# A change to a kernel

A Trainium2 kernel in Tile for eight cores. Each change is traced through the code before it is run; then its result is given, and at the end why.

## The inputs

From the reference program:

~~~python
kernel_name = 'mk_xattn_ffn_d1_seqx_r4_145707'
~~~

The reference program's inputs, by name, type and shape, before any split over the cores:

~~~text
x: bfloat16 [4, 512, 512]
ctx_2048: bfloat16 [4, 512, 512]
L0_ffn_attn_norm_w: bfloat16 [512]
L0_ffn_q_w: bfloat16 [2048, 512]
L0_ffn_k_w: bfloat16 [512, 512]
L0_ffn_v_w: bfloat16 [512, 512]
L0_ffn_o_w: bfloat16 [512, 2048]
L0_ffn_q_norm_w: bfloat16 [128]
L0_ffn_k_norm_w: bfloat16 [128]
L0_ffn_ffn_norm_w: bfloat16 [512]
L0_ffn_gate_w: bfloat16 [8, 512]
L0_ffn_wg: bfloat16 [8, 352, 512]
L0_ffn_wu: bfloat16 [8, 352, 512]
L0_ffn_wd: bfloat16 [8, 512, 352]
~~~

## The kernel

This version passes the check below. Lines that stand in the diff are not repeated here, as marked.

~~~python
# ... lines 1 to 4 stand in the diff
F = mybir.dt.float32
H = mybir.dt.float16
AL = mybir.AluOpType
AF = mybir.ActivationFunctionType
AX = mybir.AxisListType.X
HD = 128
SCALE = 1.0 / float(np.sqrt(128.0))
I32 = mybir.dt.int32
U16 = mybir.dt.uint16
MAGU = float(1.5 * 2 ** 27)
MAGIC = float(1.5 * 2 ** 14)
def input_shard_spec():
    return {
        "x": (("core_a", "core_b"), None, None),
        "ctx_2048": (("core_a", "core_b"), None, None),
    }
def _tables():
    import ml_dtypes
    pos = np.arange(512, dtype=np.float32)
    fr = 1.0 / 1000000.0 ** (np.arange(0, HD, 2, dtype=np.float32) / HD)
    ang = np.outer(pos, fr.astype(np.float32)).astype(np.float32)
    c, s = np.cos(ang), np.sin(ang)
    rope = np.concatenate([c, c, -s, s], axis=1).astype(np.float16)
    neg = -1.0e9
    p = np.arange(128)[:, None]
    k = np.arange(128)[None, :]
    own = np.where(k <= p, 0.0, neg)
    strict = np.where(k < p, 0.0, neg)
    mask = np.stack([np.concatenate([own, strict], 1), np.concatenate([own, own], 1)])
    return rope, mask.astype(ml_dtypes.bfloat16)
def kernel(tc, ins, outs):
    nc = tc.nc
    out = outs[0]
    rope_np, mask_np = _tables()
    rope_d = nc.inline_tensor(rope_np, name="rope_tab")
    mask_d = nc.inline_tensor(mask_np, name="mask_tab")
# ... lines 41 to 86 stand in the diff
        qwT = []
        for i in range(4):
            q_ = big[:, 2048 * i:2048 * i + 2048].rearrange("p (a b) -> p a b", a=4)
            nc.sync.dma_start_transpose(out=q_, in_=W["q_w"][512 * i:512 * i + 512, :])
            qwT.append(q_)
        owT = []
        for i in range(4):
            o_ = cp.tile([128, 4, 512], BF, name=f"owT{i}")
            nc.sync.dma_start_transpose(out=o_[:], in_=W["o_w"][:, 512 * i:512 * i + 512])
            owT.append(o_)
        wgT, wuT, wdT = [], [], []
        for e in range(8):
            g_ = cp.tile([128, 4, 352], BF, name=f"wgT{e}")
            u_ = cp.tile([128, 4, 352], BF, name=f"wuT{e}")
            d_ = cp.tile([128, 3, 512], BF, name=f"wdT{e}")
            nc.sync.dma_start_transpose(out=g_[:], in_=W["wg"][e])
            nc.sync.dma_start_transpose(out=u_[:], in_=W["wu"][e])
            nc.sync.dma_start_transpose(out=d_[:, 0:2, :], in_=W["wd"][e, :, 0:256])
            nc.sync.dma_start_transpose(out=d_[:, 2:3, :], in_=W["wd"][e, :, 224:352])
            wgT.append(g_)
            wuT.append(u_)
            wdT.append(d_)
        idn = cp.tile([128, 128], BF, name="idn")
        make_identity(nc, idn[:])
        idh = cp.tile([128, 128], H, name="idh")
        nc.vector.tensor_copy(idh[:], idn[:])
        ones16 = cp.tile([16, 128], BF, name="ones16")
# ... lines 114 to 122 stand in the diff
        nc.gpsimd.dma_start(out=nw[:, 1, :], in_=W["k_norm_w"][:].unsqueeze(0).to_broadcast([128, 128]))
        rows = cp.tile([16, 128], BF, name="rows")
        nc.gpsimd.dma_start(out=rows[0:4, :], in_=W["attn_norm_w"].rearrange("(a b) -> a b", a=4))
# ... lines 126 to 142 stand in the diff
            nc.vector.tensor_scalar(out=z[:], in0=hi, scalar1=0.25, scalar2=MAGU, op0=AL.add, op1=AL.add)
# ... lines 144 to 192 stand in the diff
            nc.vector.tensor_scalar(out=dq[:], in0=a4[:], scalar1=1e-4, scalar2=1.0 / 448.0, op0=AL.max, op1=AL.mult)
            iv = sm.tile([128, 4], F, name="iv")
# ... lines 195 to 221 stand in the diff
            mv = sm.tile([128, 2], F, name="mvb")
            nc.vector.bn_aggr(out=mv[:], in_=s6[:])
            v2 = sm.tile([128, 2], F, name="v2")
            nc.vector.tensor_scalar(out=v2[:, 0:1], in0=mv[:, 1:2], scalar1=1e-5, scalar2=None, op0=AL.add)
# ... lines 226 to 231 stand in the diff
            nc.vector.scalar_tensor_tensor(out=nb[:], in0=mv[:, 0:1], scalar=-1.0, in1=rs[:, 1:2], op0=AL.mult, op1=AL.mult)
            h = wk.tile([128, 512], H, name="h")
# ... lines 234 to 398 stand in the diff
            nc.vector.tensor_tensor(out=dn[:], in0=v8[:, 0:1], in1=v8[:, 1:2], op=AL.add)
            dn2 = sm.tile([128, 1], F, name="gdn2")
            nc.vector.scalar_tensor_tensor(out=dn2[:], in0=es[:], scalar=1e-9, in1=dn[:], op0=AL.mult, op1=AL.add)
            rd = sm.tile([128, 1], F, name="grd")
            nc.vector.reciprocal(rd[:], dn2[:])
# ... lines 404 to 439 stand in the diff
                cc.remote_dma_broadcast_einops(every[j], mine[j][:], remote_sem=recv, repeat="R p f -> S p R f")
                cc.wait_inc(recv, 16, acquire=[every[j]])
            for b in range(4):
                eng = nc.sync if b % 2 else nc.scalar
                eng.dma_start(
# ... lines 445 to 453 stand in the diff
~~~

## The check

Each version is built for the chip and then run in the instruction-level simulator with its race detector on. The run must end, and the outputs must be finite and agree with the reference within bounds. A version can fail by a data race, a semaphore race, a deadlock, NaN or inf, wrong values, a read of memory that it has not written, or a refusal by the build. The simulator fills memory that was never written with NaN and refuses most reads of bytes that still belong to an earlier tile. Tile gives a tile its slot at its first write; tiles of one tag take their slots in the order in which the code first writes them, while other ready work may be reordered; a deadlock over slots is found when the kernel is built.

## Change 1, to the kernel above

~~~diff
--- before.py
+++ after.py
@@ -1,4 +1,5 @@
 import numpy as np
+from contextlib import ExitStack
 from concourse import mybir, bass
 from concourse.masks import make_identity
 BF = mybir.dt.bfloat16
@@ -41,46 +42,67 @@
     x_d, ctx_d = ins["x"], ins["ctx_2048"]
     W = {k[len("L0_ffn_"):]: v for k, v in ins.items() if k.startswith("L0_ffn_")}
     par = nc.scalar.partition_id() % 2
-    from contextlib import ExitStack
+    def run(*streams):
+        state = [[list(gens), [], depth, lag, 0] for gens, depth, lag in streams]
+        while any(x[0] or x[1] for x in state):
+            for x in state:
+                q, a, depth, lag, wait = x
+                x[4] = max(0, wait - 1)
+                if q and len(a) < depth and x[4] == 0:
+                    a.append(q.pop(0))
+                    x[4] = lag
+                for gen in list(a):
+                    if next(gen, StopIteration) is StopIteration:
+                        a.remove(gen)
+    held = {"mm": 0, "tp": 0, "acc": 0}
+    banks = {"mm": 4, "tp": 2, "acc": 2}
+    def take(tag, n=1):
+        while held[tag] + n > banks[tag]:
+            yield
+        held[tag] += n
+    def give(tag, n=1):
+        held[tag] -= n
     with ExitStack() as st:
         cp = st.enter_context(tc.sbuf_pool(name="cp", bufs=1))
-        wk = st.enter_context(tc.sbuf_pool(name="wk", bufs=2))
-        sm = st.enter_context(tc.sbuf_pool(name="sm", bufs=4))
+        sm = st.enter_context(tc.sbuf_pool(name="sm", bufs=6))
         ps = st.enter_context(tc.psum_pool(name="ps", bufs=1))
+        est = ExitStack()
+        ep = est.enter_context(tc.sbuf_pool(name="ep", bufs=1))
+        wk = est.enter_context(tc.sbuf_pool(name="wk", bufs=3))
         def mm_tile():
             return ps.tile([128, 512], F, name="mm", tag="mm", bufs=4)
         def tp_tile(dt=H):
             return ps.tile([128, 8, 128], dt, name="tp", tag="tp", bufs=2)
         def acc_tile():
             return ps.tile([128, 512], F, name="acc", tag="acc", bufs=2)
-        xt = cp.tile([128, 4, 512], BF, name="xt")
-        rp = cp.tile([128, 4, 256], H, name="rp")
+        def b4(ap):
+            return ap.unsqueeze(2).to_broadcast([128, 4, 128])
+        def v4(ap):
+            return ap.rearrange("p (a b) -> p a b", a=4)
+        def bt(ap, n):
+            return ap.unsqueeze(1).to_broadcast([128, n, ap.shape[-1]])
+        xt = ep.tile([128, 4, 512], BF, name="xt")
+        rp = ep.tile([128, 4, 256], H, name="rp")
         mk = cp.tile([128, 256], BF, name="mk")
         xv = x_d[0].rearrange("(i two) d -> two i d", two=2)
         rv = rope_d.rearrange("(i two) d -> two i d", two=2)
-        ctxT = cp.tile([128, 4, 512], BF, name="ctxT")
+        ctxT = ep.tile([128, 4, 512], BF, name="ctxT")
         nc.sync.dma_start_transpose(out=ctxT[:], in_=ctx_d[0])
         oth = (par + 1) % 2
-        for t in range(4):
-            sel = par if t % 2 == 0 else oth
-            j = t // 2
-            nc.scalar.dma_start(
-                out=xt[:, t, :].unsqueeze(0).rearrange("o p d -> p o d"),
-                in_=xv[bass.ds(sel, 1), 128 * j:128 * j + 128, :].rearrange("o p d -> p o d"),
-            )
-        for t in range(4):
-            sel = par if t % 2 == 0 else oth
-            j = t // 2
-            nc.scalar.dma_start(
-                out=rp[:, t, :].unsqueeze(0).rearrange("o p d -> p o d"),
-                in_=rv[bass.ds(sel, 1), 128 * j:128 * j + 128, :].rearrange("o p d -> p o d"),
-            )
+        for src, dst in ((xv, xt), (rv, rp)):
+            for t in range(4):
+                sel = par if t % 2 == 0 else oth
+                j = t // 2
+                nc.scalar.dma_start(
+                    out=dst[:, t, :].unsqueeze(0).rearrange("o p d -> p o d"),
+                    in_=src[bass.ds(sel, 1), 128 * j:128 * j + 128, :].rearrange("o p d -> p o d"),
+                )
         nc.scalar.dma_start(
             out=mk[:].unsqueeze(0).rearrange("o p d -> p o d"),
             in_=mask_d[bass.ds(par, 1), :, :].rearrange("o p d -> p o d"),
         )
-        kwT = cp.tile([128, 4, 512], BF, name="kwT")
-        vwT = cp.tile([128, 4, 512], BF, name="vwT")
+        kwT = ep.tile([128, 4, 512], BF, name="kwT")
+        vwT = ep.tile([128, 4, 512], BF, name="vwT")
         nc.sync.dma_start_transpose(out=kwT[:], in_=W["k_w"][:, :])
         nc.sync.dma_start_transpose(out=vwT[:], in_=W["v_w"][:, :])
         big = cp.tile([128, 8192], BF, name="big")
@@ -114,9 +136,10 @@
         nc.vector.memset(ones16[:], 1.0)
         eps5 = cp.tile([128, 1], F, name="eps5")
         nc.vector.memset(eps5[:], 1e-5)
-        eps6 = cp.tile([128, 1], F, name="eps6")
-        nc.vector.memset(eps6[:], 1e-6)
-        nh = cp.tile([128, 16], F, name="nh")
+        eps6 = cp.tile([128, 2], F, name="eps6")
+        nc.vector.memset(eps6[:, 0:1], 1e-6)
+        nc.vector.memset(eps6[:, 1:2], 128e-6)
+        nh = cp.tile([128, 1], F, name="nh")
         nc.vector.memset(nh[:], -0.5)
         nw = cp.tile([128, 2, 128], BF, name="nw")
         nc.gpsimd.dma_start(out=nw[:, 0, :], in_=W["q_norm_w"][:].unsqueeze(0).to_broadcast([128, 128]))
@@ -126,17 +149,8 @@
         nc.gpsimd.dma_start(out=rows[4:8, :], in_=W["ffn_norm_w"].rearrange("(a b) -> a b", a=4))
         gw = cp.tile([8, 512], BF, name="gw")
         nc.gpsimd.dma_start(out=gw[:], in_=W["gate_w"][:, :])
-        def rsqrt(o_, i_, n):
-            nc.gpsimd.tensor_tensor(out=o_, in0=i_, in1=nh[:, 0:n], op=AL.pow)
-        tp = tp_tile(BF)
-        nc.tensor.transpose(tp[:, 0, 0:8], rows[0:8, :], idn[0:8, 0:8])
         ncol = cp.tile([128, 8], F, name="ncol")
-        nc.vector.tensor_copy(ncol[:], tp[:, 0, 0:8])
-        tp = tp_tile(BF)
-        for k in range(4):
-            nc.tensor.transpose(tp[:, k, 0:8], gw[:, 128 * k:128 * k + 128], idn[0:8, 0:8])
         gwT = cp.tile([128, 4, 8], BF, name="gwT")
-        nc.vector.tensor_copy(gwT[:], tp[:, 0:4, 0:8])
         def e4m3(dst, y):
             hi = y.bitcast(U16).rearrange("p (n two) -> p n two", two=2)[:, :, 1]
             z = wk.tile([128, 512], F, name="vd", tag="vd")
@@ -144,49 +158,113 @@
             zi = z[:].bitcast(I32)
             nc.vector.tensor_scalar(out=zi, in0=zi, scalar1=20, scalar2=None, op0=AL.logical_shift_left)
             nc.vector.tensor_scalar(out=dst, in0=z[:], scalar1=MAGIC, scalar2=MAGIC, op0=AL.add, op1=AL.subtract)
-        am = sm.tile([128, 16], BF, name="am", bufs=1)
-        for kb in range(4):
-            nc.vector.tensor_reduce(out=am[:, 4 * kb:4 * kb + 4], in_=ctxT[:, kb, :].rearrange("p (a b) -> p a b", a=4),
-                                    axis=AX, op=AL.max, apply_absolute_value=True)
-        tp = tp_tile(BF)
-        nc.tensor.transpose(tp[0:16, 0, :], am[:], idn[:])
-        amc = sm.tile([16, 1], F, name="amc", bufs=1)
-        nc.vector.tensor_reduce(out=amc[:], in_=tp[0:16, 0, :], axis=AX, op=AL.max)
-        dg = sm.tile([16, 16], BF, name="dg", bufs=1)
-        nc.vector.tensor_scalar(out=dg[:], in0=idn[0:16, 0:16], scalar1=amc[:], scalar2=None, op0=AL.mult)
-        mb = mm_tile()
-        nc.tensor.matmul(mb[:, 0:16], lhsT=ones16[:], rhs=dg[:], start=True, stop=True)
-        safe = sm.tile([128, 16], F, name="csafe", bufs=1)
-        nc.vector.tensor_scalar(out=safe[:], in0=mb[:, 0:16], scalar1=1e-6, scalar2=None, op0=AL.max)
-        cinv = sm.tile([128, 16], F, name="cinv", bufs=1)
-        cdq = sm.tile([128, 16], F, name="cdq", bufs=1)
-        nc.vector.tensor_scalar(out=cdq[:], in0=safe[:], scalar1=1.0 / 448.0, scalar2=None, op0=AL.mult)
-        nc.vector.reciprocal(cinv[:], cdq[:])
-        wq = cp.tile([128, 4, 512], H, name="wq")
-        def b4(ap):
-            return ap.unsqueeze(2).to_broadcast([128, 4, 128])
-        def v4(ap):
-            return ap.rearrange("p (a b) -> p a b", a=4)
-        def ctx_quant(kb):
-            y = wk.tile([128, 512], F, name="cy", tag="vy")
-            for b in range(4):
-                nc.scalar.activation(y[:, 128 * b:128 * b + 128], ctxT[:, kb, 128 * b:128 * b + 128], AF.Copy, scale=cinv[:, 4 * kb + b:4 * kb + b + 1])
-            q = wk.tile([128, 512], H, name="cq", tag="vq")
-            e4m3(q[:], y[:])
-            nc.gpsimd.tensor_tensor(out=v4(wq[:, kb, :]), in0=v4(q[:]), in1=b4(cdq[:, 4 * kb:4 * kb + 4]), op=AL.mult)
-        def x_quant(t):
+        wq = ep.tile([128, 4, 512], H, name="wq")
+        hT = ep.tile([128, 4, 4, 128], H, name="hT")
+        tabq = ep.tile([128, 2, 2, 128], H, name="tabq")
+        tabk = ep.tile([128, 4, 2, 128], H, name="tabk")
+        x1o = cp.tile([128, 2, 512], F, name="x1o")
+        hid = cp.tile([128, 2, 512], F, name="hid")
+        kT = cp.tile([128, 4, 512], H, name="kT")
+        vS = cp.tile([128, 4, 512], H, name="vS")
+        qT = cp.tile([128, 16, 256], H, name="qT")
+        flag = {}
+        def ctx_gen():
+            am = sm.tile([128, 16], BF, name="am", bufs=1)
+            for kb in range(4):
+                nc.vector.tensor_reduce(out=am[:, 4 * kb:4 * kb + 4], in_=v4(ctxT[:, kb, :]),
+                                        axis=AX, op=AL.max, apply_absolute_value=True)
+            yield from take("tp")
+            tp = tp_tile(BF)
+            nc.tensor.transpose(tp[0:16, 0, :], am[:], idn[:])
+            yield
+            amc = sm.tile([16, 1], F, name="amc", bufs=1)
+            nc.vector.tensor_reduce(out=amc[:], in_=tp[0:16, 0, :], axis=AX, op=AL.max)
+            give("tp")
+            dg = sm.tile([16, 16], BF, name="dg", bufs=1)
+            nc.vector.tensor_scalar(out=dg[:], in0=idn[0:16, 0:16], scalar1=amc[:], scalar2=None, op0=AL.mult)
+            yield from take("mm")
+            mb = mm_tile()
+            nc.tensor.matmul(mb[:, 0:16], lhsT=ones16[:], rhs=dg[:], start=True, stop=True)
+            yield
+            cinv = sm.tile([128, 16], F, name="cinv", bufs=1)
+            cdq = sm.tile([128, 16], F, name="cdq", bufs=1)
+            nc.vector.tensor_scalar(out=cdq[:], in0=mb[:, 0:16], scalar1=1e-6, scalar2=1.0 / 448.0, op0=AL.max, op1=AL.mult)
+            give("mm")
+            nc.vector.reciprocal(cinv[:], cdq[:])
+            for kb in range(4):
+                y = wk.tile([128, 512], F, name="cy", bufs=2)
+                if kb % 2:
+                    nc.gpsimd.tensor_tensor(out=v4(y[:]), in0=v4(ctxT[:, kb, :]), in1=b4(cinv[:, 4 * kb:4 * kb + 4]), op=AL.mult)
+                else:
+                    for b in range(4):
+                        nc.scalar.activation(y[:, 128 * b:128 * b + 128], ctxT[:, kb, 128 * b:128 * b + 128], AF.Copy, scale=cinv[:, 4 * kb + b:4 * kb + b + 1])
+                q = wk.tile([128, 512], H, name="cq", tag="vq")
+                e4m3(q[:], y[:])
+                nc.gpsimd.tensor_tensor(out=v4(wq[:, kb, :]), in0=v4(q[:]), in1=b4(cdq[:, 4 * kb:4 * kb + 4]), op=AL.mult)
+                yield
+            flag["ctx"] = 1
+            yield from take("tp", 2)
+            tp = tp_tile(BF)
+            nc.tensor.transpose(tp[:, 0, 0:8], rows[0:8, :], idn[0:8, 0:8])
+            nc.vector.tensor_copy(ncol[:], tp[:, 0, 0:8])
+            tp = tp_tile(BF)
+            for k in range(4):
+                nc.tensor.transpose(tp[:, k, 0:8], gw[:, 128 * k:128 * k + 128], idn[0:8, 0:8])
+            nc.vector.tensor_copy(gwT[:], tp[:, 0:4, 0:8])
+            give("tp", 2)
+            flag["ncol"] = 1
+            yield
+            rq = rp[:].rearrange("p (j two) d -> p j two d", two=2)[:, :, 0, :]
+            for dst, src, n, wi in ((tabk[:], rp[:], 4, 1), (tabq[:], rq, 2, 0)):
+                nc.vector.tensor_tensor(out=dst[:, :, 0, :], in0=src[:, :, 0:128], in1=bt(nw[:, wi, :], n), op=AL.mult)
+                nc.vector.tensor_tensor(out=dst[:, :, 1, 0:64], in0=src[:, :, 128:192], in1=bt(nw[:, wi, 64:128], n), op=AL.mult)
+                nc.vector.tensor_tensor(out=dst[:, :, 1, 64:128], in0=src[:, :, 192:256], in1=bt(nw[:, wi, 0:64], n), op=AL.mult)
+                yield
+        def norm_rope(pm, tab, dstT, ev, sc2):
+            ss = sm.tile([128, 4], F, name="ss")
+            jk = wk.tile([128, 4, 128], H, name="jk", bufs=2)
+            for hh in range(4):
+                nc.scalar.activation(jk[:, hh, :], pm[:, 128 * hh:128 * hh + 128], AF.Square, accum_out=ss[:, hh:hh + 1])
+            sd = sm.tile([128, 4], F, name="sd4")
+            nc.scalar.activation(sd[:], ss[:], AF.Sqrt, scale=sc2 / 128.0, bias=eps6[:, 0:1] if sc2 == 1.0 else eps6[:, 1:2])
+            yield
+            r4 = sm.tile([128, 4], F, name="r4")
+            nc.vector.reciprocal(r4[:], sd[:])
+            qb = wk.tile([128, 4, 128], H, name="qb", tag="vq")
+            give("mm")
+            nc.vector.tensor_tensor(out=qb[:], in0=v4(pm[:]), in1=b4(r4[:]), op=AL.mult)
+            t1 = wk.tile([128, 4, 128], H, name="t1", tag="vh")
+            nc.vector.tensor_tensor(out=t1[:], in0=qb[:], in1=bt(tab[:, 0, :], 4), op=AL.mult)
+            t2 = wk.tile([128, 4, 128], H, name="t2", tag="xd")
+            nc.gpsimd.tensor_tensor(out=t2[:, :, 0:64], in0=qb[:, :, 64:128], in1=bt(tab[:, 1, 0:64], 4), op=AL.mult)
+            nc.gpsimd.tensor_tensor(out=t2[:, :, 64:128], in0=qb[:, :, 0:64], in1=bt(tab[:, 1, 64:128], 4), op=AL.mult)
+            yield
+            yield from take("acc")
+            tr = acc_tile()
+            for hh in range(4):
+                nc.tensor.matmul(tr[:, 128 * hh:128 * hh + 128], lhsT=t1[:, hh, :], rhs=idh[:], start=True, stop=False)
+                nc.tensor.matmul(tr[:, 128 * hh:128 * hh + 128], lhsT=t2[:, hh, :], rhs=idh[:], start=False, stop=True)
+            yield
+            if ev:
+                nc.vector.tensor_copy(dstT, v4(tr[:]))
+            else:
+                nc.scalar.copy(dstT, v4(tr[:]))
+            give("acc")
+        def chain(t):
             s6 = sm.tile([128, 6], F, name="s6")
             nc.vector.bn_stats(out=s6[:], in_=xt[:, t, :])
             mv = sm.tile([128, 2], F, name="mv")
             nc.vector.bn_aggr(out=mv[:], in_=s6[:])
             sd = sm.tile([128, 1], F, name="sd")
             nc.scalar.activation(sd[:], mv[:, 1:2], AF.Sqrt, bias=eps5[:])
+            yield
             rs = sm.tile([128, 1], F, name="rs")
             nc.vector.reciprocal(rs[:], sd[:])
             nb = sm.tile([128, 1], F, name="nb")
             nc.vector.scalar_tensor_tensor(out=nb[:], in0=mv[:, 0:1], scalar=-1.0, in1=rs[:], op0=AL.mult, op1=AL.mult)
             xn = wk.tile([128, 512], F, name="xn", tag="xn")
             nc.scalar.activation(xn[:], xt[:, t, :], AF.Identity, scale=rs[:], bias=nb[:])
+            yield
             a4 = sm.tile([128, 4], F, name="a4")
             nc.vector.tensor_reduce(out=a4[:], in_=v4(xn[:]), axis=AX, op=AL.max, apply_absolute_value=True)
             dq = sm.tile([128, 4], F, name="dq")
@@ -195,27 +273,32 @@
             nc.vector.reciprocal(iv[:], dq[:])
             y = wk.tile([128, 512], F, name="xy", tag="vy")
             nc.gpsimd.tensor_tensor(out=v4(y[:]), in0=v4(xn[:]), in1=b4(iv[:]), op=AL.mult)
+            yield
             q = wk.tile([128, 512], H, name="xq", tag="vq")
             e4m3(q[:], y[:])
             xd = wk.tile([128, 512], H, name="xd")
             nc.gpsimd.tensor_tensor(out=v4(xd[:]), in0=v4(q[:]), in1=b4(dq[:]), op=AL.mult)
+            yield
+            yield from take("tp")
             tp = tp_tile()
             for b in range(4):
                 nc.tensor.transpose(tp[:, b, :], xd[:, 128 * b:128 * b + 128], idh[:])
             xT = wk.tile([128, 4, 128], H, name="xT")
             nc.scalar.copy(xT[:], tp[:, 0:4, :])
-            return xT
-        x1o = cp.tile([128, 2, 512], F, name="x1o")
-        hid = cp.tile([128, 2, 512], F, name="hid")
-        hT = cp.tile([128, 4, 4, 128], H, name="hT")
-        def stage1(t, xT):
+            give("tp")
+            yield
+            while "ctx" not in flag:
+                yield
+            yield from take("mm")
             pm = mm_tile()
             for k in range(4):
                 nc.tensor.matmul(pm[:], lhsT=xT[:, k, :], rhs=wq[:, k, :], start=k == 0, stop=k == 3)
+            yield
             if t % 2 == 0:
                 x1 = x1o[:, t // 2, :]
             else:
                 x1 = wk.tile([128, 512], F, name="x1t", tag="xn")[:]
+            give("mm")
             nc.vector.tensor_tensor(out=x1, in0=pm[:], in1=xt[:, t, :], op=AL.add)
             s6 = sm.tile([128, 6], F, name="s6b")
             nc.vector.bn_stats(out=s6[:], in_=x1)
@@ -226,6 +309,7 @@
             nc.vector.tensor_scalar(out=v2[:, 1:2], in0=mv[:, 1:2], scalar1=1.0 + 1e-6, scalar2=1e-11, op0=AL.mult, op1=AL.add)
             sd = sm.tile([128, 2], F, name="sdb")
             nc.scalar.activation(sd[:], v2[:], AF.Sqrt)
+            yield
             rs = sm.tile([128, 2], F, name="rsb")
             nc.vector.reciprocal(rs[:], sd[:])
             nb = sm.tile([128, 1], F, name="nbb")
@@ -234,165 +318,159 @@
             nc.scalar.activation(h[:], x1, AF.Identity, scale=rs[:, 1:2], bias=nb[:])
             if t % 2 == 0:
                 nc.gpsimd.tensor_scalar(out=hid[:, t // 2, :], in0=x1, scalar1=mv[:, 0:1], scalar2=rs[:, 0:1], op0=AL.subtract, op1=AL.mult)
+            yield
+            while "ncol" not in flag:
+                yield
+            yield from take("tp")
             tp = tp_tile()
             for b in range(4):
                 nc.tensor.transpose(tp[:, b, :], h[:, 128 * b:128 * b + 128], idh[:])
             nc.vector.tensor_tensor(out=hT[:, t], in0=tp[:, 0:4, :], in1=b4(ncol[:, 0:4]), op=AL.mult)
-        tabq = cp.tile([128, 2, 2, 128], H, name="tabq")
-        tabk = cp.tile([128, 4, 2, 128], H, name="tabk")
-        def bt(ap, n):
-            return ap.unsqueeze(1).to_broadcast([128, n, ap.shape[-1]])
-        def table(dst, src, n, wi):
-            nc.vector.tensor_tensor(out=dst[:, :, 0, :], in0=src[:, :, 0:128], in1=bt(nw[:, wi, :], n), op=AL.mult)
-            nc.vector.tensor_tensor(out=dst[:, :, 1, 0:64], in0=src[:, :, 128:192], in1=bt(nw[:, wi, 64:128], n), op=AL.mult)
-            nc.vector.tensor_tensor(out=dst[:, :, 1, 64:128], in0=src[:, :, 192:256], in1=bt(nw[:, wi, 0:64], n), op=AL.mult)
-        def norm_rope(pm, tab, dstT, ev):
-            ss = sm.tile([128, 4], F, name="ss")
-            jk = wk.tile([128, 128], H, name="jk")
-            for hh in range(4):
-                nc.scalar.activation(jk[:], pm[:, 128 * hh:128 * hh + 128], AF.Square, accum_out=ss[:, hh:hh + 1])
-            sd = sm.tile([128, 4], F, name="sd4")
-            nc.scalar.activation(sd[:], ss[:], AF.Sqrt, scale=1.0 / 128.0, bias=eps6[:])
-            r4 = sm.tile([128, 4], F, name="r4")
-            nc.vector.reciprocal(r4[:], sd[:])
-            qb = wk.tile([128, 4, 128], H, name="qb", tag="vq")
-            nc.vector.tensor_tensor(out=qb[:], in0=v4(pm[:]), in1=b4(r4[:]), op=AL.mult)
-            t1 = wk.tile([128, 4, 128], H, name="t1", tag="vh")
-            nc.vector.tensor_tensor(out=t1[:], in0=qb[:], in1=bt(tab[:, 0, :], 4), op=AL.mult)
-            t2 = wk.tile([128, 4, 128], H, name="t2", tag="xd")
-            nc.gpsimd.tensor_tensor(out=t2[:, :, 0:64], in0=qb[:, :, 64:128], in1=bt(tab[:, 1, 0:64], 4), op=AL.mult)
-            nc.gpsimd.tensor_tensor(out=t2[:, :, 64:128], in0=qb[:, :, 0:64], in1=bt(tab[:, 1, 64:128], 4), op=AL.mult)
-            tr = mm_tile()
-            for hh in range(4):
-                nc.tensor.matmul(tr[:, 128 * hh:128 * hh + 128], lhsT=t1[:, hh, :], rhs=idh[:], start=True, stop=False)
-                nc.tensor.matmul(tr[:, 128 * hh:128 * hh + 128], lhsT=t2[:, hh, :], rhs=idh[:], start=False, stop=True)
-            if ev:
-                nc.vector.tensor_copy(dstT, v4(tr[:]))
-            else:
-                nc.scalar.copy(dstT, v4(tr[:]))
-        kT = cp.tile([128, 4, 512], H, name="kT")
-        vS = cp.tile([128, 4, 512], H, name="vS")
-        qT = cp.tile([128, 16, 256], H, name="qT")
-        def kv(t):
+            give("tp")
+            flag["h", t] = 1
+            yield
+            yield from take("mm", 2)
             pk = mm_tile()
             for k in range(4):
                 nc.tensor.matmul(pk[:], lhsT=hT[:, t, k, :], rhs=kwT[:, k, :], start=k == 0, stop=k == 3)
             pv = mm_tile()
             for k in range(4):
                 nc.tensor.matmul(pv[:], lhsT=hT[:, t, k, :], rhs=vwT[:, k, :], start=k == 0, stop=k == 3)
+            yield
             nc.scalar.copy(vS[:, t, :], pv[:])
-            norm_rope(pk, tabk[:, t], kT[:, :, 128 * t:128 * t + 128], 0)
+            give("mm")
+            yield from norm_rope(pk, tabk[:, t], kT[:, :, 128 * t:128 * t + 128], 0, 1.0)
         def qp(t, g):
+            while ("h", t) not in flag:
+                yield
+            j = t // 2
+            yield from take("mm")
             pq = mm_tile()
             for k in range(4):
                 nc.tensor.matmul(pq[:], lhsT=hT[:, t, k, :], rhs=qwT[g][:, k, :], start=k == 0, stop=k == 3)
-            j = t // 2
-            norm_rope(pq, tabq[:, j], qT[:, 4 * g:4 * g + 4, 128 * j:128 * j + 128], j)
-        xTs = [x_quant(0)]
-        for kb in range(4):
-            ctx_quant(kb)
-        xTs.append(x_quant(1))
-        stage1(0, xTs[0])
-        table(tabk[:], rp[:], 4, 1)
-        table(tabq[:], rp[:].rearrange("p (j two) d -> p j two d", two=2)[:, :, 0, :], 2, 0)
-        xTs.append(x_quant(2))
-        stage1(1, xTs[1])
-        kv(0)
-        xTs.append(x_quant(3))
-        stage1(2, xTs[2])
-        kv(1)
-        stage1(3, xTs[3])
-        kv(2)
-        kv(3)
-        for g in range(4):
-            for t in (0, 2):
-                qp(t, g)
+            yield
+            yield from norm_rope(pq, tabq[:, j], qT[:, 4 * g:4 * g + 4, 128 * j:128 * j + 128], j, 128.0)
+        ENG = mybir.EngineType
+        with tc.manual_schedule(engines={ENG.PE, ENG.Activation, ENG.DVE, ENG.Pool}):
+            run(
+                ([ctx_gen()], 1, 1),
+                ([chain(t) for t in range(4)], 4, 3),
+                ([qp(t, g) for g in range(4) for t in (0, 2)], 3, 1),
+            )
         for e in range(8):
             nc.gpsimd.memset(wdT[e][0:32, 2, :], 0.0)
+        est.close()
+        lp = st.enter_context(tc.sbuf_pool(name="lp", bufs=2))
         aT = qT
-        def softmax_block(sp, nh_, nk, P):
-            mx = sm.tile([128, 2], F, name="mx")
-            nc.vector.tensor_reduce(out=mx[:, 0:nh_], in_=sp, axis=AX, op=AL.max)
-            nm = sm.tile([128, 2], F, name="nm")
-            nc.vector.tensor_scalar(out=nm[:, 0:nh_], in0=mx[:, 0:nh_], scalar1=-SCALE, scalar2=None, op0=AL.mult)
-            sums = sm.tile([128, 2], F, name="sums")
-            for i in range(nh_):
-                nc.scalar.activation(P[:, i, :], sp[:, i, :], AF.Exp, bias=nm[:, i:i + 1], scale=SCALE, accum_out=sums[:, i:i + 1])
-            ri = sm.tile([128, 2], F, name="ri")
-            nc.vector.reciprocal(ri[:, 0:nh_], sums[:, 0:nh_])
-            for i in range(nh_):
-                nc.vector.tensor_scalar(out=P[:, i, :], in0=P[:, i, :], scalar1=ri[:, i:i + 1], scalar2=None, op0=AL.mult)
-        for g in range(4):
-            PT0 = wk.tile([128, 4, 2, 128], H, name="PT0", bufs=2)
+        h2T = lp.tile([128, 2, 4, 128], H, name="h2T", bufs=1)
+        base = x1o
+        Wb = lp.tile([128, 2, 8, 128], BF, name="Wb", bufs=1)
+        mine = [lp.tile([128, 512], BF, name=f"mine{j}", bufs=1) for j in range(2)]
+        def attn(g, j, hp):
+            nh_ = 2 - j
+            nk = 256 * (1 + j)
+            kbs = 2 * (1 + j)
+            h0 = 4 * g + 2 * hp
+            n = 4 // (1 + j)
+            yield from take("mm", 2)
+            Ps = []
+            sps = []
+            for i in range(2):
+                sp = mm_tile()
+                spv = sp[:].rearrange("p (a b) -> p a b", a=nh_)
+                for a in range(nh_):
+                    hq = h0 + i * nh_ + a
+                    nc.tensor.matmul(spv[:, a, :], lhsT=qT[:, hq, 128 * j:128 * j + 128], rhs=kT[:, g, 0:nk], start=True, stop=False)
+                    nc.tensor.matmul(spv[:, a, nk - 256:nk], lhsT=idn[:], rhs=mk[:], start=False, stop=True)
+                sps.append(spv)
+            yield
+            nms = []
+            for i in range(2):
+                nm = sm.tile([128, 2], F, name="nm")
+                nc.vector.tensor_reduce(out=nm[:, 0:nh_], in_=sps[i], axis=AX, op=AL.max, negate=True)
+                nms.append(nm)
+            yield
+            sums = []
+            for i in range(2):
+                P = lp.tile([128, nh_, nk], H, name=f"P{j}", tag="P", bufs=6)
+                su = sm.tile([128, 2], F, name="sums")
+                for a in range(nh_):
+                    nc.scalar.activation(P[:, a, :], sps[i][:, a, :], AF.Exp, bias=nms[i][:, a:a + 1], accum_out=su[:, a:a + 1])
+                Ps.append(P)
+                sums.append(su)
+            give("mm", 2)
+            yield
+            for i in range(2):
+                ri = sm.tile([128, 2], F, name="ri")
+                nc.vector.reciprocal(ri[:, 0:nh_], sums[i][:, 0:nh_])
+                nc.gpsimd.tensor_tensor(out=Ps[i][:], in0=Ps[i][:], in1=ri[:, 0:nh_].unsqueeze(2).to_broadcast([128, nh_, nk]), op=AL.mult)
+            yield
+            yield from take("tp")
             tp = tp_tile()
-            for hp in range(2):
-                sp = mm_tile()
-                spv = sp[:].rearrange("p (a b) -> p a b", a=2)
-                P = wk.tile([128, 2, 256], H, name="P0", tag="P1", bufs=4)
-                for i in range(2):
-                    hq = 4 * g + 2 * hp + i
-                    nc.tensor.matmul(spv[:, i, :], lhsT=qT[:, hq, 0:128], rhs=kT[:, g, 0:256], start=True, stop=False)
-                    nc.tensor.matmul(spv[:, i, :], lhsT=idn[:], rhs=mk[:], start=False, stop=True)
-                softmax_block(spv, 2, 256, P)
-                for i in range(2):
-                    for b in range(2):
-                        nc.tensor.transpose(tp[:, 4 * hp + 2 * i + b, :], P[:, i, 128 * b:128 * b + 128], idh[:])
-            nc.vector.tensor_copy(PT0[:].rearrange("p a b c -> p (a b) c"), tp[:])
+            for i in range(2):
+                for b in range(4):
+                    nc.tensor.transpose(tp[:, 4 * i + b, :], Ps[i][:].rearrange("p a b -> p (a b)")[:, 128 * b:128 * b + 128], idh[:])
+            yield
+            PT = lp.tile([128, 8, 128], H, name="PT", bufs=3)
+            if hp:
+                nc.vector.tensor_copy(PT[:], tp[:])
+            else:
+                nc.scalar.copy(PT[:], tp[:])
+            give("tp")
+            yield
+            yield from take("acc")
             po = acc_tile()
-            for b in range(2):
-                nc.tensor.matmul(po[:].rearrange("p (a b) -> p a b", a=4), lhsT=vS[:, b, 128 * g:128 * g + 128], rhs=PT0[:, :, b, :], start=b == 0, stop=b == 1)
-            nc.scalar.copy(aT[:, 4 * g:4 * g + 4, 0:128], po[:].rearrange("p (a b) -> p a b", a=4))
-            PT1 = wk.tile([128, 4, 4, 128], H, name="PT1", bufs=2)
-            for hp in range(2):
-                tp = tp_tile()
-                for i in range(2):
-                    hq = 4 * g + 2 * hp + i
-                    sp = mm_tile()
-                    P = wk.tile([128, 1, 512], H, name="P1", tag="P1", bufs=4)
-                    nc.tensor.matmul(sp[:], lhsT=qT[:, hq, 128:256], rhs=kT[:, g, :], start=True, stop=False)
-                    nc.tensor.matmul(sp[:, 256:512], lhsT=idn[:], rhs=mk[:], start=False, stop=True)
-                    softmax_block(sp[:].unsqueeze(1), 1, 512, P)
-                    for b in range(4):
-                        nc.tensor.transpose(tp[:, 4 * i + b, :], P[:, 0, 128 * b:128 * b + 128], idh[:])
-                nc.vector.tensor_copy(PT1[:, 2 * hp:2 * hp + 2].rearrange("p a b c -> p (a b) c"), tp[:])
-            po = acc_tile()
-            for b in range(4):
-                nc.tensor.matmul(po[:].rearrange("p (a b) -> p a b", a=4), lhsT=vS[:, b, 128 * g:128 * g + 128], rhs=PT1[:, :, b, :], start=b == 0, stop=b == 3)
-            nc.scalar.copy(aT[:, 4 * g:4 * g + 4, 128:256], po[:].rearrange("p (a b) -> p a b", a=4))
-        h2T = cp.tile([128, 2, 4, 128], H, name="h2T")
-        base = x1o
-        Wb = cp.tile([128, 2, 8, 128], BF, name="Wb")
+            pov = po[:, 0:128 * n].rearrange("p (a b) -> p a b", a=n)
+            PTv = PT[:].rearrange("p (h k) q -> p h k q", h=n)
+            for b in range(kbs):
+                nc.tensor.matmul(pov, lhsT=vS[:, b, 128 * g:128 * g + 128], rhs=PTv[:, :, b, :], start=b == 0, stop=b == kbs - 1)
+            yield
+            nc.scalar.copy(aT[:, h0:h0 + n, 128 * j:128 * j + 128], pov)
+            give("acc")
+            flag["a", j] = flag.get(("a", j), 0) + n
         def oproj(j):
+            while flag.get(("a", j), 0) < 16:
+                yield
+            yield from take("mm")
             pm = mm_tile()
             for hq in range(16):
                 nc.tensor.matmul(pm[:], lhsT=aT[:, hq, 128 * j:128 * j + 128], rhs=owT[hq // 4][:, hq % 4, :], start=hq == 0, stop=hq == 15)
-            h2 = wk.tile([128, 512], F, name="hid2", tag="xn")
+            yield
+            h2 = lp.tile([128, 512], F, name="hid2")
             nc.vector.tensor_tensor(out=h2[:], in0=pm[:], in1=hid[:, j, :], op=AL.add)
-            jk = wk.tile([128, 512], BF, name="jk2", tag="vq")
+            give("mm")
+            jk = lp.tile([128, 512], BF, name="jk2")
             ss = sm.tile([128, 1], F, name="ss2")
             nc.scalar.activation(jk[:], h2[:], AF.Square, accum_out=ss[:])
-            nc.gpsimd.tensor_tensor(out=base[:, j, :], in0=h2[:], in1=x1o[:, j, :], op=AL.add)
+            yield
             ms = sm.tile([128, 1], F, name="ms2")
             nc.vector.tensor_scalar(out=ms[:], in0=ss[:], scalar1=1.0 / 512.0, scalar2=1e-6, op0=AL.mult, op1=AL.add)
             r = sm.tile([128, 1], F, name="r2")
-            rsqrt(r[:], ms[:], 1)
-            hb = wk.tile([128, 512], H, name="hb", tag="h")
+            nc.gpsimd.tensor_tensor(out=r[:], in0=ms[:], in1=nh[:], op=AL.pow)
+            nc.gpsimd.tensor_tensor(out=base[:, j, :], in0=h2[:], in1=x1o[:, j, :], op=AL.add)
+            yield
+            hb = lp.tile([128, 512], H, name="hb")
             nc.vector.tensor_scalar(out=hb[:], in0=h2[:], scalar1=r[:], scalar2=None, op0=AL.mult)
+            yield
+            yield from take("tp")
             tp = tp_tile()
             for b in range(4):
                 nc.tensor.transpose(tp[:, b, :], hb[:, 128 * b:128 * b + 128], idh[:])
-            for b in range(4):
-                nc.vector.tensor_scalar(out=h2T[:, j, b, :], in0=tp[:, b, :], scalar1=ncol[:, 4 + b:5 + b], scalar2=None, op0=AL.mult)
-            pl = mm_tile()
+            yield
+            nc.vector.tensor_tensor(out=h2T[:, j], in0=tp[:, 0:4, :], in1=b4(ncol[:, 4:8]), op=AL.mult)
+            give("tp")
+            yield from take("acc")
+            pl = acc_tile()
             for k in range(4):
                 nc.tensor.matmul(pl[:, 0:8], lhsT=h2T[:, j, k, :], rhs=gwT[:, k, :], start=k == 0, stop=k == 3)
-            mx = sm.tile([128, 1], F, name="gmx")
-            nc.vector.tensor_reduce(out=mx[:], in_=pl[:, 0:8], axis=AX, op=AL.max)
+            yield
             nm = sm.tile([128, 1], F, name="gnm")
-            nc.vector.tensor_scalar(out=nm[:], in0=mx[:], scalar1=-1.0, scalar2=None, op0=AL.mult)
+            nc.vector.tensor_reduce(out=nm[:], in_=pl[:, 0:8], axis=AX, op=AL.max, negate=True)
             ex = sm.tile([128, 8], F, name="gex")
             es = sm.tile([128, 1], F, name="ges")
+            give("acc")
             nc.scalar.activation(ex[:], pl[:, 0:8], AF.Exp, bias=nm[:], accum_out=es[:])
+            yield
             v8 = sm.tile([128, 8], F, name="gv8")
             nc.vector.max(out=v8[:], in_=ex[:])
             dn = sm.tile([128, 1], F, name="gdn")
@@ -404,36 +482,60 @@
             c1 = sm.tile([128, 8], F, name="gc1")
             nc.vector.scalar_tensor_tensor(out=c1[:], in0=ex[:], scalar=v8[:, 1:2], in1=ex[:], op0=AL.is_ge, op1=AL.mult)
             cb = sm.tile([128, 8], BF, name="gcb")
-            nc.vector.tensor_scalar(out=cb[:], in0=c1[:], scalar1=rd[:], scalar2=None, op0=AL.mult)
+            nc.vector.tensor_scalar(out=cb[:], in0=c1[:], scalar1=rd[:], scalar2=0.5, op0=AL.mult, op1=AL.mult)
+            yield
             for hf in range(2):
-                pw = mm_tile()
+                yield from take("acc")
+                pw = acc_tile()
                 for e in range(4):
                     ee = 4 * hf + e
                     nc.tensor.matmul(pw[:, 128 * e:128 * e + 128], lhsT=cb[:, ee:ee + 1].to_broadcast([128, 128]), rhs=idn[:], start=True, stop=True)
-                nc.scalar.copy(Wb[:, j, 4 * hf:4 * hf + 4, :], pw[:].rearrange("p (a b) -> p a b", a=4))
+                nc.scalar.copy(Wb[:, j, 4 * hf:4 * hf + 4, :], v4(pw[:]))
+                give("acc")
+                yield
+            flag["w", j] = 1
         ICOL = [(0, 128), (128, 256), (224, 352)]
         every = [big[:, 4096 * j:4096 * j + 4096].rearrange("p (a b) -> p a b", a=8) for j in range(2)]
-        mine = [cp.tile([128, 512], BF, name=f"mine{j}") for j in range(2)]
         def moe(j):
-            py = acc_tile()
-            for e in range(8):
+            def up(e):
                 pg = mm_tile()
                 pu = mm_tile()
-                for i, (a, b) in enumerate(ICOL):
-                    for k in range(4):
-                        nc.tensor.matmul(pg[:, 128 * i:128 * i + 128], lhsT=wgT[e][:, k, a:b], rhs=h2T[:, j, k, :], start=k == 0, stop=k == 3)
-                for i, (a, b) in enumerate(ICOL):
-                    for k in range(4):
-                        nc.tensor.matmul(pu[:, 128 * i:128 * i + 128], lhsT=wuT[e][:, k, a:b], rhs=h2T[:, j, k, :], start=k == 0, stop=k == 3)
-                sg = wk.tile([128, 384], BF, name="sg", tag="vh")
-                nc.scalar.activation(sg[:], pg[:, 0:384], AF.Silu)
-                su = wk.tile([128, 3, 128], BF, name="su", tag="xd")
+                for w, p in ((wgT[e], pg), (wuT[e], pu)):
+                    for i, (a, b) in enumerate(ICOL):
+                        for k in range(4):
+                            nc.tensor.matmul(p[:, 128 * i:128 * i + 128], lhsT=w[:, k, a:b], rhs=h2T[:, j, k, :], start=k == 0, stop=k == 3)
+                return pg, pu
+            def act(e, pg, pu):
+                th = lp.tile([128, 384], F, name="th")
+                nc.scalar.activation(th[:], pg[:, 0:384], AF.Tanh, scale=0.5)
+                sg = lp.tile([128, 384], F, name="sg")
+                nc.vector.scalar_tensor_tensor(out=sg[:], in0=th[:], scalar=1.0, in1=pg[:, 0:384], op0=AL.add, op1=AL.mult)
+                su = lp.tile([128, 3, 128], BF, name="su")
                 nc.vector.tensor_tensor(out=su[:].rearrange("p a b -> p (a b)"), in0=pu[:, 0:384], in1=sg[:], op=AL.mult)
-                ac = wk.tile([128, 3, 128], BF, name="ac", tag="xT")
-                nc.gpsimd.tensor_tensor(out=ac[:], in0=su[:], in1=Wb[:, j, e, :].unsqueeze(1).to_broadcast([128, 3, 128]), op=AL.mult)
+                ac = lp.tile([128, 3, 128], BF, name="ac")
+                nc.gpsimd.tensor_tensor(out=ac[:], in0=su[:], in1=bt(Wb[:, j, e, :], 3), op=AL.mult)
+                return ac
+            def down(py, e, ac):
                 for i in range(3):
                     nc.tensor.matmul(py[:], lhsT=ac[:, i, :], rhs=wdT[e][:, i, :], start=e == 0 and i == 0, stop=e == 7 and i == 2)
+            while ("w", j) not in flag or (j and "y0" not in flag):
+                yield
+            yield from take("acc")
+            py = acc_tile()
+            prev = None
+            for e in range(8):
+                yield from take("mm", 2)
+                pg, pu = up(e)
+                if prev is not None:
+                    down(py, e - 1, prev)
+                yield
+                prev = act(e, pg, pu)
+                give("mm", 2)
+                yield
+            down(py, 7, prev)
             nc.vector.tensor_tensor(out=mine[j][:], in0=py[:], in1=base[:, j, :], op=AL.add)
+            give("acc")
+            flag[f"y{j}"] = 1
         def gather(j):
             with tc.collective(replica_groups=[list(range(8))], shared_outs=[every[j]], sems=1) as cc:
                 (recv,) = cc.sems
@@ -445,9 +547,14 @@
                     out=out[b].rearrange("(j p two) d -> j p two d", j=2, two=2)[j],
                     in_=every[j][:, 2 * b:2 * b + 2, :],
                 )
-        oproj(0)
-        oproj(1)
-        moe(0)
+        def mid():
+            run(
+                ([attn(g, 0, 0) for g in range(4)] + [attn(g, 1, hp) for g in range(4) for hp in range(2)], 3, 2),
+                ([oproj(0), oproj(1)], 1, 1),
+                ([moe(0)], 1, 1),
+            )
+        with tc.manual_schedule(engines={ENG.PE, ENG.Activation, ENG.DVE, ENG.Pool}):
+            mid()
         gather(0)
-        moe(1)
+        run(([moe(1)], 1, 1))
         gather(1)
~~~

### Trace

1. The hunks in order.
 - Imports: `ExitStack` moves to the top of the file.
 - Scheduling helpers: `run`, `held`, `banks`, `take`, `give` are Python emission code. Pools become `cp`, `sm` (bufs 6), `ps`, `ep`, `wk` (bufs 3).
 - Loads: the `xt`/`rp` loops merge; several tiles move to `ep`.
 - Constants: `eps6` grows to [128,2], `nh` shrinks to [128,1], `rsqrt` goes.
 - Stage 1: context, x chains and q projections become generators over tags mm, tp, acc, vq, vh, xd, xn, under `tc.manual_schedule`.
 - `est.close()`, then pool `lp`.
 - Attention is regrouped; `oproj` and `moe` become generators; Silu becomes Tanh with a halved weight.

2. Generator mechanics. Does `run` end? `next(gen, StopIteration) is StopIteration` removes finished generators, since a yield gives None. `flag["a", j]` gains 4 from each of four j=0 jobs, and 2 from each of eight j=1 jobs, so both reach 16 and `oproj` passes its test. `moe(1)` needs "w",1 and "y0"; both are set inside `mid()`. No generator spins for ever.

3. Rounds of stage 1. `ctx_gen` writes the four `wq` blocks in r3 to r6, then sets "ctx" and "ncol" in r7. Chains start at r1, r4, r7, r10. Chain 0 makes `xT` in r5, waits one round, does `pm` in r7, `x1` in r8, `h` in r9, `hT` in r10. The q jobs for (t0,g0) and (t0,g1) both see ("h",0) in r10. Each chain reads `wq` and `ncol` only after its flag, and the tables (r8, r9) precede the first `norm_rope` use in r12.

4. PSUM. Tags mm 4, tp 2, acc 2 make 8 banks of 2 KiB. In r10 the two q jobs hold 2 mm; in r11 chain 0 takes 2, making 4. In r12 it gives one, chain 2 takes one, then the q jobs give two. In r16 chain 2 asks for 2 while 3 are held, so `take` yields until r18. Calls such as `give("mm")` stand just before the last read, yet no yield lies between, so the read is emitted before any new taker. Counts close.

5. SBUF slots of shared tags: can live tiles exceed three? `vh`: q jobs' two `t1` (r12) plus chain 0's (r13) make three. `xn`: at most one `xn` with `x1t` of t=1 and t=3. `xT`: chain 0 releases in r7 before chain 1 allocates in r8.
 `xd` holds both `t2` and chain tiles named "xd": two q `t2` in r12, chain 0's `t2` in r13, and chain 3 (r10 start, fourth step r13) writes its `xd` in r13 too. That is four for three slots, because chains precede q jobs within a round.

6. Does that fourth tile lock up? Its writer is Pool, `nc.gpsimd.tensor_tensor(out=v4(xd[:])...`. It needs the release by the first q job's `tr` matmuls, emitted later in r13 on PE. PE first issues chain 1's `pk`/`pv`, whose `hT` came from DVE in r12 and whose mm slots were freed by ACT and DVE work already emitted. The `tr` matmuls need `t1` and `t2` of r12, ahead of the blocked Pool instruction, and free acc slots. Nothing in that path waits on chain 3's `xd`, so with per-engine order the wait resolves. If the build walked all engines in one global order it would stick; the code names a set of engines, which fits per-engine queues, but no printed line settles it.

7. Small tiles. `sd4` lives over one yield while its owner holds an mm bank, so at most 4 of 6 slots. Chain statistics: at most 4. In `attn`, three jobs with two `nm`, two `sums`, two `P` each give 6, equal to `bufs=6`. `PT`: three jobs, three slots.

8. SBUF bytes. `cp`: weights and `big` 102400, `x1o`, `hid`, `kT`, `vS`, `qT` 24576, small tiles about 3400, so near 130400. `ep`: six of 4096 plus `rp` 2048, `tabk` 2048, `tabq` 1024 gives 29696. `wk`: eight tags, 11264 × 3 = 33792, plus `cy` 4096 and `jk` 2048, 39936. `sm`: 32 tags × 6 × at most 32 is 6144, plus about 200. Sum about 206400 against about 212800 (the Trainium skill's SBUF page gives about 208 KiB usable). It fits by roughly 6 KiB.

9. Pool change. After `est.close()`, is an `ep` or `wk` tile read? Attention uses `qT`, `kT`, `vS`, `mk`, `idn` from `cp`; `oproj` uses `hid`, `x1o`, `ncol`, `gwT` from `cp`; `moe` uses weights from `cp` and `lp` tiles. None reaches back. `lp` sums to under 40 KB, inside the freed region.

10. Values. For q, `scale=sc2 / 128.0` = 1 with bias 128e-6 gives sqrt(128)·rms, so q carries SCALE and Exp needs none. The mask is now unscaled, still near -1e9. `negate=True` yields the bias directly. j=0: block 4i+2a+k is head 2i+a, key block k, matching `"p (h k) q -> p h k q", h=4`. j=1: 4i+k with h=2 matches. The mask lands at columns nk-256, which is 0 and 256.

11. `aT = qT` aliasing: each job overwrites only heads h0 to h0+n-1 at its own j columns, after its own scores; no other job reads those.

12. MoE. 0.5·g·(1+tanh(g/2)) equals silu; the 0.5 sits in `cb`, exact in bf16. `down(py, e - 1, prev)` covers e=0..6 and the call after the loop covers 7, so start and stop flags each fire once. `ac` has two slots with at most two live.

13. Operand rules. Pool touches only SBUF (`qb`, `P`, `su`, `ms`); DVE operations take one PSUM tensor each (`pg` with `th`, `tp` with `ncol`). All start at partition 0. Score groups in one bank run one after the other, so a second `start=True` clears bits of a finished group only, as the Trainium skill's PSUM page describes.

14. `gather(j)` still follows its `moe(j)`, with `mine` written before. The opening lines of the collective are left out, but the diff leaves their order alone.

15. Weighing: no certain fault was found. The riskiest access is the fourth `xd` tile in r13, a possible slot deadlock at build, closed by the `tr` matmuls being independent of it. Second is the SBUF margin. The forecast is a pass.

Verdict before the run: it passes the check (chance of passing: 73 in 100).

### Result

The version passed the check.

## Why change 1 passed

A near version deadlocked:

~~~text
concourse.bass_interp.DeadlockException: Deadlock detected!
Tile acc_604 (needed by I-605, InstMatmult from kernel.py::229) is waiting for a slot of tag 'acc' (without tag= or offset=, a tile's tag is its name) of pool 'ps' (bufs=2); all of that tag's slots are held by acc_586, acc_595.
If the tiles on a line above must be live at the same time, raise bufs= for their tag or give some of them another tag.
Core 0, ins I-606, InstMatmult from kernel.py::230 deadlocked waiting for instruction I-605, InstMatmult from kernel.py::229 to start in instruction I-606
[cut]
~~~

From that version to this one (the hunks that bear on the fault; 24 others are left out):

~~~diff
--- before.py
+++ after.py
@@ -55,4 +55,12 @@
                     if next(gen, StopIteration) is StopIteration:
                         a.remove(gen)
+    held = {"mm": 0, "tp": 0, "acc": 0}
+    banks = {"mm": 4, "tp": 2, "acc": 2}
+    def take(tag, n=1):
+        while held[tag] + n > banks[tag]:
+            yield
+        held[tag] += n
+    def give(tag, n=1):
+        held[tag] -= n
     with ExitStack() as st:
         cp = st.enter_context(tc.sbuf_pool(name="cp", bufs=1))
@@ -225,4 +240,5 @@
             nc.gpsimd.tensor_tensor(out=t2[:, :, 64:128], in0=qb[:, :, 0:64], in1=bt(tab[:, 1, 64:128], 4), op=AL.mult)
             yield
+            yield from take("acc")
             tr = acc_tile()
             for hh in range(4):
@@ -234,4 +250,5 @@
             else:
                 nc.scalar.copy(dstT, v4(tr[:]))
+            give("acc")
         def chain(t):
             s6 = sm.tile([128, 6], F, name="s6")
~~~

The place most likely to break is tag `acc`, with `bufs=2`. Each `tr` is written in one round and copied out in the next. Recounted, the q jobs (t0,g0) and (t0,g1) write their `tr` in r13, and chain 0 reaches `tr = acc_tile()` in r14, before the q jobs, since chains run first in a round.

The near version's message fits a third tile written there: `acc_586` and `acc_595` hold both slots, and `acc_604` is needed by I-605, the `t1` matmul, with the `t2` matmul I-606 behind it. The ids lie nine apart, one tile and eight matmuls each.

The cut message does not print the rest of the ring; likely it is this. Chain 3's transposes come after chain 0's `tr` on PE in r14. Its `nc.scalar.copy(xT[:], tp[:, 0:4, :])` waits for them, and the q jobs' `nc.scalar.copy(dstT, v4(tr[:]))`, which would free a slot, stands behind it on Activation.

Here `yield from take("acc")` finds `held` at 2 in r14, so chain 0 yields. The q jobs emit their copies and `give("acc")`, and chain 0 writes in r15. The deciding rule comes from the message and the code: under the manual order, a tile beyond `bufs` must not be emitted ahead of work that its slot's release depends on, where that work stands behind the blocked instruction on its engine or behind work that waits for the blocked engine.

On a chip. No chip run of this version is shown, and a pass in the simulator leaves that open.

The trace in hindsight. The forecast was right. Step 4 decided it only in part: it ran mm through r18 and saw that each `give` has no yield before its last read, but never ran acc, where two q tiles meet chain 0's in r14. Step 15 named the fourth `xd` tile instead. That recounts as true: two `t2` in r12, then chain 0's `t2` and chain 3's `xd` in r13, for three slots. The pass settles that this wait resolves, and that the space fits (about 206240 bytes recounted against about 212800). One step is false in a detail: step 14 says that the opening lines of the collective are left out, but `with tc.collective(replica_groups=[list(range(8))], shared_outs=[every[j]], sems=1) as cc:` and `(recv,) = cc.sems` stand in the diff as unchanged lines, so its conclusion holds. Step 6 left the build's order open as unsettled by any printed line.

To carry over. When interleaved generators fix the engine order by hand, count the live tiles of every tag round by round, PSUM tags with few slots first. For each tile past `bufs`, check whether the release it needs is emitted behind work that waits on the blocked engine.
